# A change to a kernel

A Trainium2 kernel in raw Bass. Each change is traced through the code before it is run; then its result is given, and at the end why.

## The inputs

From the reference program:

~~~python
kernel_name = 'mk_audio_tower_d2_tok_audfeat1024_r4_d2a8c1'
~~~

The reference program's inputs, by name, type and shape:

~~~text
x: float32 [8, 750, 128]
L0_tok_W: float32 [256, 256]
L0_tok_b: float32 [256]
L0_tok_gamma: float32 [256]
L0_tok_beta: float32 [256]
L0_attn_Wq: float32 [256, 1024]
L0_attn_Wk: float32 [256, 1024]
L0_attn_Wv: float32 [256, 1024]
L0_attn_Wo: float32 [1024, 256]
L0_attn_bo: float32 [256]
L0_ffn_router_w: float32 [256, 4]
L0_ffn_router_b: float32 [4]
L0_ffn_w1: float32 [4, 256, 1024]
L0_ffn_w3: float32 [4, 256, 1024]
L0_ffn_w2: float32 [4, 1024, 256]
L1_attn_phazor_real: float32 [256]
L1_attn_phazor_imag: float32 [256]
L1_attn_phazor_init_real: float32 [256]
L1_attn_phazor_init_imag: float32 [256]
L1_attn_last_conv_real: float32 [256]
L1_attn_last_conv_imag: float32 [256]
L1_ffn_w_gate: float32 [768, 256]
L1_ffn_w_up: float32 [768, 256]
L1_ffn_w_down: float32 [256, 768]
~~~

## The kernel

This version passes the check below. Parts that the changes do not touch are left out, as marked.

~~~python
from contextlib import ExitStack
import numpy as np
import concourse.bass as bass
from concourse import mybir
from concourse.alu_op_type import AluOpType as ALU
F32 = mybir.dt.float32
F32R = mybir.dt.float32r
BF16 = mybir.dt.bfloat16
ACT = mybir.ActivationFunctionType
AX_X = mybir.AxisListType.X
AX_XY = mybir.AxisListType.XY
P = 128
# ... lines 13 to 15 left out
TOK = -(-TIME // PATCH) * (FREQ // PATCH)
# ... lines 17 to 19 left out
HEADS, HEAD = 16, 64
INNER = HEADS * HEAD
PAIRS = HEADS // 2
# ... lines 23 to 44 left out
TABLES = ("x_parts", "rope_sin", "attn_bo", "x_rows", "mask", "ident_b", "mask_f", "ident_f", "router_w", "router_bias",
# ... lines 46 to 54 left out
def tokens_in(nc, psum, a, consts, ident, vec, decay, first, weights, h0_rows, x_dram, tables, cos, made):
    ctx, sb, sem = scopes(nc, made)
    with ctx:
# ... lines 58 to 94 left out
        with nc.Block() as block:
            @block.sync
            def _(sp):
# ... lines 98 to 105 left out
                for dst, src in ((cos, a["c_cos"]), (tables["rope_sin"][:], a["c_sin"]), (tables["mask_f"][:], a["c_mask"]),
# ... lines 107 to 156 left out
            def _(act):
# ... lines 158 to 183 left out
                def keep(b):
# ... lines 185 to 188 left out
                    act.activation(kept_in(b, 0), psum[:, 4 + 2 * u:6 + 2 * u, 0:TOK], ACT.Copy).then_inc(x_high, 1)
                def split_high(i):
                    act.wait_ge(arrived[i], 16)
                    act.activation(weights[i][0], staged[i][:], ACT.Copy).then_inc(w_high, 1)
# ... lines 193 to 251 left out
                    dve.tensor_copy(tables["before"][:], tables["before_f"][:])
                    dve.tensor_copy(tables["slot_base"][:], moe_const(tables["moe_consts"], "region"))
                    dve.tensor_copy(tables["mask"][:], tables["mask_f"][:])
# ... lines 255 to 315 left out
            def _(pool):
                def affine(b):
                    t = h[:, b % 3, :, :]
                    wide = lambda i: per_col[:, i:i + 1, :].broadcast_to((P, T, DIM))
                    pool.wait_ge(h_scaled, b + 1)
                    pool.tensor_tensor(t, t, wide(1), ALU.mult).then_inc(h_gained, 1)
                    pool.wait_ge(h_gained, b + 1)
                    pool.tensor_tensor(t, t, wide(2), ALU.add).then_inc(h_made, 1)
                def split_low(i):
                    high, low = weights[i]
                    pool.wait_ge(w_high, i + 1)
                    pool.tensor_tensor(low[:, cut:cols], staged[i][:, cut:cols], high[:, cut:cols].bitcast(F32),
                                       ALU.subtract).then_inc(w_low_pool, 1)
                for b in range(3):
                    pool.memset(h[:, b, 2, :], 0.0).then_inc(cleared, 1)
                pool.wait_ge(rows_in, 16)
                for i in range(BATCH + 1):
                    if here(i):
                        affine(i)
                    if 0 <= i - SPLIT_FROM - 1 < len(matrices):
                        split_low(i - SPLIT_FROM - 1)
TILE_SLOTS = 384
BLOCKS = TILE_SLOTS // P
CAPACITY = -(-TOKENS // TILE_SLOTS) * TILE_SLOTS
EXPERT_TILES = (2 * TOKENS - EXPERTS) // TILE_SLOTS + EXPERTS
CHUNKS = FFN // P
CHUNK_COLS = 4 * P + DIM
ROW = DIM + EXPERTS + 4
GATES_AT, ID_AT = DIM, DIM + EXPERTS
ALL_TILES = BATCH * TILES
MOE_CONSTS = {"ties": EXPERTS * EXPERTS, "upto": EXPERTS * EXPERTS, "region": EXPERTS, "expert": EXPERTS,
              "fills": CAPACITY // TILE_SLOTS, "tile": EXPERT_TILES, "tile_row": EXPERT_TILES}
MOE_COLS = sum(MOE_CONSTS.values())
def moe_const(t, name):
    at = 0
    for n, width in MOE_CONSTS.items():
        if n == name:
            return t[:, at:at + width]
        at += width
def token_rows(dram, b):
    at = b * TOK
    return (dram[at:at + 2 * P, :].rearrange("(k p) c -> p k c", p=P), dram[at + 2 * P:at + TOK, :])
RAW_CHUNKS, EARLY_CHUNKS, AHEAD_ROWS = 4, 2, 4
SHARED_COLS = 5 * TOK + 2 * (3 * P + TOK)
def attention(nc, psum, h0_rows, x_dram, weights, a, consts, ident, x_slots, h_rows, onehot, where, shared, raw_w, w_in,
              scattered, tables, made):
    ctx, sb, sem = scopes(nc, made)
    with ctx:
        T = TILES
        x, sin, bo, rows, mask, ident_b, _, _, w, bias, cm, ids, _, before, ones_b, base = (tables[n] for n in TABLES)
        wq, wk, wv = ([w.rearrange("p (c n) -> p c n", c=2) for w in weights[n]] for n in range(3))
# ... lines 367 to 373 stand in the diff
        row_sum = sb("row_sum", [P, 2, 4])
        inv_sum = sb("inv_sum", [P, 2, 2, TILES])
        inv_wide = sb("inv_wide", [P, 2, TILES, P])
        inv_rows = sb("inv_rows", [P, TOK])
        PROBS_AT = [0, P, 3 * P]
        probs = shared[:, 5 * TOK:SHARED_COLS].rearrange("p (u n) -> p u n", u=2)
        pt = [sb(f"pt_{part}", [P, 2, 2, TOK], F32R) for part in ("high", "low")]
        o = [sb(f"o_{part}", [P, PAIRS, TOK], F32R) for part in ("high", "low")]
        resid = sb("resid", [P, T, DIM])
        h = sb("attn_h", [P, T, DIM])
        xt = sb("router_x", [P, 2, TOK])
        holder = sb("holder", [P, 2 * PAIRS])
        stats = sb("row_stats", [P, T, 6])
        moments = sb("row_moments", [P, T, 2])
        std = sb("row_std", [P, T])
        rstd = sb("row_rstd", [P, T])
        shift = sb("row_shift", [P, T])
        odds = sb("odds", [P, 2, T, EXPERTS])
        top = sb("odds_top", [P, T])
        gt = sb("odds_gt", [P, T, EXPERTS, EXPERTS])
        eq = sb("odds_eq", [P, T, EXPERTS, EXPERTS])
        rank = sb("rank", [P, T, EXPERTS])
        chosen = sb("chosen", [P, 2, T, EXPERTS], BF16)
        total = sb("odds_total", [P, T])
        slot = sb("slot", [P, T, EXPERTS])
        slot_sum = sb("slot_sum", [P, T])
        slots = sb("slots", [P, 2, 2, T])
        slots_u = sb("slots_u", [P, 2, 2, T], mybir.dt.uint32)
        fill = sb("fill", [P, EXPERTS, CAPACITY // TILE_SLOTS])
        count = sb("tile_count", [P, EXPERTS])
        upto = sb("upto", [P, EXPERTS, EXPERTS])
        ends = sb("tile_ends", [P, EXPERTS])
        past = sb("past", [P, EXPERT_TILES, EXPERTS])
        owner = sb("owner", [P, EXPERT_TILES])
        start_of = sb("start_of", [P, EXPERT_TILES])
        place = sb("place", [P, 2, EXPERT_TILES])
        slots_cleared = sem("slots_cleared")
        (summed, std_made, rstd_made, x_made, x_turned, xt_kept, logits_made, odds_read, shifted, odds_made,
         chosen_made, prefix_made, prefix_read, gates_made, slots_made, bo_added, table_made, step_made, h_stored) = (
            sem(f"route_{n}") for n in
            "summed std_made rstd_made x_made x_turned xt_kept logits_made odds_read shifted odds_made "
# ... lines 415 to 427 stand in the diff
        ROUTE_X, ROUTE_LOGITS, ROUTE_PREFIX = (3, 4), 5, 7
        SCATTER_AT = {5: ((0, 0), (0, 1)), 7: ((1, 0),), 9: ((1, 1),), 11: ((2, 0),), 13: ((2, 1),)}
        LEAD = 3
        TILE_ORDER = (2, 0, 1)
        VALUE_ORDER = (2, 0, 1)
        three = ((0, 0), (0, 1), (1, 0))
        swap = [i ^ 1 for i in range(32)]
        def score_bank(par, it):
            if it == 2:
                return psum[0:TILE_ROWS[2], 2 + par, 0:TOK]
            return psum[:, par, P * it:P * it + P * (it + 1)]
        def both_scores(it):
            if it == 2:
                return psum[0:TILE_ROWS[2], 2:4, 0:TOK]
            return psum[:, 0:2, P * it:P * it + P * (it + 1)]
        def probs_t(j):
            return (0, 0, TOK) if j == 0 else (1, 0, TOK - P) if j == 1 else (1, TOK - P, TOK - 2 * P)
        def turned_inverse(it):
            return psum[:, (BANK_PT, BANK_PT + 1, BANK_O)[it], TOK:TOK + TILE_ROWS[it]]
        def padded(part, t, half):
            rows = v[part][0:TILE_ROWS[t], t, 4 * half:4 * half + 4, :]
            return rows.rearrange("p c (k n) -> p c k n", k=3)[:, :, 0:3:2, :]
        def values_bank(t, half):
            return psum[0:TILE_ROWS[t], 2 * t + half, :].rearrange("p (c k n) -> p c k n", c=4, k=2)
        def out_bank(b, t):
            at = ((0, 1, 2) if b == LAST else (6, 7, 6))[t]
            return psum[0:TILE_ROWS[t], at, 0:DIM]
        def turned_bank(b, c):
            return psum[:, (4 + c) if b == LAST else BANK_PROJ, 0:TOK]
        def logits(b):
            return psum[:, 3 if b == LAST else BANK_PROJ, 0:T * EXPERTS].rearrange("p (t e) -> p t e", e=EXPERTS)
        def prefix(b):
            return psum[:, BANK_O if b == LAST else BANK_PROJ, 0:(T + 1) * EXPERTS].rearrange("p (t e) -> p t e", e=EXPERTS)
        const = lambda name: moe_const(cm, name)
        with nc.Block(no_gpsimd_drain=True) as block:
            @block.sync
            def _(sp):
                for b in range(BATCH + 1):
                    if b:
                        sp.wait_ge(out_kept, T * b)
                    if b < BATCH:
                        many, few = token_rows(h0_rows, b)
                        sp.dma_start(resid[:, 0:2, :], many).then_inc(resid_in, 16)
                        sp.dma_start(resid[0:TILE_ROWS[2], 2, :], few).then_inc(resid_in, 16)
                    if b:
                        many, few = token_rows(h_rows, b - 1)
                        sp.dma_start(many, h[:, 0:2, :]).then_inc(h_stored, 16)
                        sp.dma_start(few, h[0:TILE_ROWS[2], 2, :]).then_inc(h_stored, 16)
                    if b == 0:
                        sp.dma_start(h_rows[TOKENS:TOKENS + TILE_SLOTS, :],
                                     a["c_slots"][0:TILE_SLOTS, 0:DIM]).then_inc(slots_cleared, 16)
                        for e in range(EXPERTS):
                            sp.dma_start(x_slots[e * CAPACITY:(e + 1) * CAPACITY, :],
                                         a["c_slots"]).then_inc(slots_cleared, 16)
                    if b + 2 < BATCH:
                        sp.wait_ge(proj_made, 2 * PAIRS * (b + 1))
                        sp.dma_start(x[:, b % 2, :, :, :].bitcast(F32),
                                     x_dram[:, :, :, tokens_of(b + 2)]).then_inc(x_loaded[b % 2], 16)
                sp.wait_ge(table_made, 1)
                e = sp.value_load(where[0:1, 0, 0:1], min_val=0, max_val=EXPERTS - 1)
                for f in range(EARLY_CHUNKS):
                    sp.dma_start(raw_w[:, f, :], a["experts"][bass.ds(e, 1), f, :, :]
                                 .rearrange("e p c -> p (e c)")).then_inc(w_in[f], 16)
                sp.wait_ge(slots_cleared, 16 * (EXPERTS + 1))
                sp.wait_ge(h_stored, 32 * BATCH)
            @block.tensor
            def _(pe):
                pe.sem_inc(scores_made, CR_SCORES)
                pe.sem_inc(turned, CR_TURN)
                pe.sem_inc(mixed, CR_MIX)
                pe.wait_ge(cleared, CLEARED)
                def seventh_read(engine, b, c):
                    for at, cc in enumerate(ROUTE_X):
                        if cc == c:
                            engine.wait_ge(xt_kept, 2 * (b - 1) + at + 1)
                    if c == ROUTE_LOGITS:
                        engine.wait_ge(odds_read, b)
                    if c == ROUTE_PREFIX and b == LAST:
                        engine.wait_ge(prefix_read, b)
                def project(b, n):
                    c, k = n % (2 * PAIRS) // 2, n % 2
# ... lines 509 to 515 stand in the diff
                        pe.wait_ge(prefix_read, b - 1)
                    if 2 * LEAD <= n and b:
                        seventh_read(pe, b, (n - 1) // 2 - LEAD)
                    wqk = (wq, wk)[k]
                    for i, (hw, hx) in enumerate(three):
                        for half in range(2):
                            last = pe.matmul(psum[:, BANK_PROJ, 0:TOK], wqk[hw][:, half, P * c:P * (c + 1)],
                                             x[:, m % 2, hx, half, :], start=(i == half == 0),
                                             stop=(i == 2 and half == 1))
                    last.then_inc(proj_made, 1)
                def scores(b, c):
                    pe.wait_ge(exp_made, 16 * b + 2 * c + CR_EXP)
                    for it in range(TILES):
                        ni = TILE_ROWS[it]
                        for half in range(2):
                            for par in range(2):
                                r = slice(HEAD * par, HEAD * (par + 1))
                                pe.matmul(score_bank(par, it)[:, P * it:P * it + ni], ident_b[r, half, 0:ni],
                                          mask[r, half, 0:ni], start=(it != 1 and half == 0), stop=False,
                                          skip_group_check=True)
                    pe.wait_ge(qk_ready, 16 * b + 2 * c + 2 + CR_QK)
                    for it in TILE_ORDER:
                        ni = TILE_ROWS[it]
                        nj = P * it + ni
                        for i, (hq, hk) in enumerate(three):
                            for par in range(2):
                                r = slice(HEAD * par, HEAD * (par + 1))
                                last = pe.matmul(score_bank(par, it), qk[hq][r, c % 2, 0, P * it:P * it + ni],
                                                 qk[hk][r, c % 2, 1, 0:nj], start=False, stop=(i == 2),
                                                 skip_group_check=True)
                        if it != 0:
                            last.then_inc(scores_made, 1)
                def turn(b, h):
                    pe.wait_ge(exp_made, 16 * b + h + 1 + CR_EXP)
                    pe.wait_ge(pt_ready, 16 * b + h + CR_PT)
                    if h % 2 == 0 and 16 * b + h:
                        pe.wait_ge(inv_kept, 2 * (8 * b + h // 2) - 1)
                    for j in range(TILES):
                        bank, col, _ = probs_t(j)
                        for it in range(j, TILES):
                            ni, nj = TILE_ROWS[it], TILE_ROWS[j]
                            at, src = col + P * (it - j), PROBS_AT[it] + P * j
                            last = pe.transpose(psum[0:nj, BANK_PT + bank, at:at + ni],
                                                probs[0:ni, h % 2, src:src + nj], ident[0:ni, 0:ni])
                    if h % 2:
                        pe.wait_ge(inv_spread, 8 * b + h // 2 + 1)
                        last = turn_inverse(b, h // 2, (0, 1))
                    last.then_inc(turned, 1)
                def turn_inverse(b, c, tiles):
                    for it in tiles:
                        ni = TILE_ROWS[it]
                        last = pe.transpose(turned_inverse(it), inv_wide[0:ni, c % 2, it, :], ident[0:ni, 0:ni])
                    return last
                def mix(b, h):
                    c, par = h // 2, h % 2
                    pe.wait_ge(pt_ready, 16 * b + h + 1 + CR_PT)
                    if par == 0:
                        pe.wait_ge(o_ready, 8 * b + c + CR_O)
# ... lines 574 to 596 left out
                def output(b, t, pairs=range(PAIRS)):
                    n = TILE_ROWS[t]
                    for i, (hw, ho) in enumerate(three):
                        for c in pairs:
                            last = pe.matmul(out_bank(b, t), o[ho][:, c, P * t:P * t + n], wo[hw][:, c, :],
                                             start=(i == c == 0), stop=(i == 2 and c == PAIRS - 1),
                                             skip_group_check=True)
                    if pairs[-1] == PAIRS - 1:
                        last.then_inc(out_made, 1)
                def turn_rows(b, c):
                    pe.wait_ge(x_made, T * (b + 1))
                    for k in range(T):
                        n = TILE_ROWS[k]
                        last = pe.transpose(turned_bank(b, c)[:, P * k:P * k + n], rows[0:n, b % 2, k, P * c:P * (c + 1)],
                                            ident[0:n, 0:n])
                    last.then_inc(x_turned, 1)
                def logit(b):
                    pe.wait_ge(xt_kept, 2 * (b + 1))
                    for k in range(T):
                        n = TILE_ROWS[k]
                        for c in range(2):
                            last = pe.matmul(logits(b)[0:n, k, :], xt[:, c, P * k:P * k + n], w[:, c, :],
                                             start=(c == 0), stop=(c == 1))
                    last.then_inc(logits_made, 1)
                def ahead_of(b):
                    pe.wait_ge(chosen_made, b + 1)
                    for k in range(T + 1):
                        some = range(min(k + 1, T))
                        for j in some:
                            n = TILE_ROWS[j]
                            m = TILE_ROWS[k] if k < T else P
                            last = pe.matmul(prefix(b)[0:m, k, :], (before if j == k else ones_b)[0:n, 0:m],
                                             chosen[0:n, b % 2, j, :], start=(j == 0), stop=(j == some[-1]))
                    last.then_inc(prefix_made, 1)
                def route(b, c):
                    if c in ROUTE_X:
                        turn_rows(b, ROUTE_X.index(c))
                    if c == ROUTE_LOGITS:
                        logit(b)
                    if c == ROUTE_PREFIX and b == LAST - 1:
                        ahead_of(b)
                def step(b, c, more):
                    turn(b, 2 * c)
                    ahead = 2 * (c + LEAD)
                    if more or ahead < 2 * PAIRS:
                        project(b, ahead)
                    if c == 0:
                        pe.wait_ge(v_low, 6 * (b + 1))
                    if c + 1 < PAIRS:
                        scores(b, c + 1)
                    elif more:
                        scores(b + 1, 0)
                    else:
                        pe.wait_ge(exp_made, 16 * BATCH + CR_EXP)
                        pe.wait_ge(o_ready, 8 * b + c + CR_O)
                        output(b, 0, range(c))
# ... lines 653 to 661 stand in the diff
                    if more or ahead < 2 * PAIRS:
                        project(b, ahead + 1)
                    elif c + 1 == PAIRS:
                        output(b, 2, range(c))
                    mix(b, 2 * c + 1)
                def begin(b):
                    pe.wait_ge(pt_ready, 16 * b + CR_PT)
                    if b:
                        pe.wait_ge(inv_kept, 16 * b - 1)
                    values(b, (2,))
# ... lines 672 to 678 stand in the diff
                    if b >= 2:
                        pe.wait_ge(out_kept, T * (b - 1) + 2)
                        ahead_of(b - 2)
                    pe.wait_ge(exp_made, 16 * b + 2 + CR_EXP)
                    values(b, (0, 1))
                    pe.wait_ge(v_low, 6 * b + 2)
                for n in range(2 * LEAD):
                    project(0, n)
                scores(0, 0)
                for b in range(BATCH):
                    begin(b)
                    for c in range(PAIRS):
                        step(b, c, b < LAST)
                pe.wait_ge(o_ready, 8 * BATCH + CR_O)
                for t in range(T):
                    output(LAST, t, range(PAIRS - 1, PAIRS))
                pe.wait_ge(pt_ready, 16 * BATCH + CR_PT)
                pe.wait_ge(inv_kept, 16 * BATCH - 1)
                turn_rows(LAST, 0)
                turn_rows(LAST, 1)
                logit(LAST)
                ahead_of(LAST)
# ... lines 701 to 706 stand in the diff
                    act.wait_ge(scores_made, 16 * b + 2 * c - 2 + CR_SCORES)
                    act.activation(qk[0][:, c % 2, n % 2, :], rotated[:, n % AHEAD_ROWS, :], ACT.Copy).then_inc(qk_high, 1)
                def exps(b, h, tiles):
                    act.wait_ge(turned, 16 * b + h + 1)
                    for it in tiles:
                        act.wait_ge(max_made, 16 * b + 2 * (h // 2) + (1 if it == 2 else 2))
                        ni, at = TILE_ROWS[it], PROBS_AT[it]
                        last = act.activation(probs[0:ni, h % 2, at:at + P * it + ni], score_bank(h % 2, it),
                                              ACT.Exp, bias=neg_max[0:ni, h % 2, it:it + 1],
                                              accum_out=row_sum[0:ni, h % 2, it:it + 1])
                    if it == 1:
                        last.then_inc(exp_made, 1)
                def turned_high(b, h):
                    act.wait_ge(turned, 16 * b + h + 1 + CR_TURN)
                    act.wait_ge(mixed, 16 * b + h + 1)
                    act.activation(pt[0][:, h % 2, :, :], psum[:, BANK_PT:BANK_PT + 2, 0:TOK],
                                   ACT.Copy).then_inc(pt_high, 1)
                def spread_inverses(b, c):
                    act.wait_ge(inv_made, 8 * b + c + 1)
                    act.activation(inv_wide[:, c % 2, :, :].rearrange("p t (u n) -> p u t n", u=2),
                                   inv_sum[:, c % 2, :, :].rearrange("p u (t o) -> p u t o", o=1)
                                   .broadcast_to((P, 2, TILES, HEAD)), ACT.Copy).then_inc(inv_spread, 1)
                def out_high(b, c):
                    act.wait_ge(o_scaled, 8 * b + c + 1)
                    act.activation(o[0][:, c, :], psum[:, BANK_O, 0:TOK], ACT.Copy).then_inc(o_high, 1)
                def deviation(b):
                    act.wait_ge(summed, T * (b + 1))
                    act.activation(std[:], moments[:, :, 1], ACT.Sqrt,
                                   bias=consts[:, EPS_LN:EPS_LN + 1]).then_inc(std_made, 1)
                def scale_rows(b, tiles):
                    act.wait_ge(rstd_made, b + 1)
                    if b >= 2:
                        act.wait_ge(scattered[b % 2], 32 * T * (b // 2))
                    for k in tiles:
                        n = TILE_ROWS[k]
                        act.activation(rows[0:n, b % 2, k, 0:DIM], h[0:n, k, :], ACT.Identity,
                                       scale=rstd[0:n, k:k + 1], bias=shift[0:n, k:k + 1]).then_inc(x_made, 1)
                def keep_turned(b, c):
                    act.wait_ge(x_turned, 2 * b + c + 1)
                    if b:
                        act.wait_ge(logits_made, b)
                    act.activation(xt[:, c, :], turned_bank(b, c), ACT.Copy).then_inc(xt_kept, 1)
                def odds_exp(b):
                    act.wait_ge(shifted, b + 1)
                    act.activation(odds[:, b % 2, :, :], odds[:, b % 2, :, :], ACT.Exp).then_inc(odds_made, 1)
                def begin(b):
                    for at, t in enumerate(VALUE_ORDER):
                        for half in range(2):
                            act.wait_ge(v_made, 6 * b + 2 * at + half + 1)
                            act.wait_ge(mixed, 16 * b + CR_MIX)
                            act.activation(padded(0, t, half), values_bank(t, half), ACT.Copy).then_inc(v_high, 1)
                        if b and at == 1:
                            deviation(b - 1)
                def step(b, c, more):
                    ahead = 2 * (c + LEAD)
                    projects = more or ahead < 2 * PAIRS
# ... lines 763 to 768 stand in the diff
                        keep_turned(b - 1, ROUTE_X.index(c))
                    turned_high(b, 2 * c + 1)
                    if more or c + 1 < PAIRS:
                        exps(b, 2 * c + 2, (0, 1))
                        exps(b, 2 * c + 3, TILE_ORDER)
                    if more or ahead <= 2 * PAIRS:
                        qk_split(b, ahead - 1)
                    if projects:
                        qk_split(b, ahead)
                    if more or c + 1 < PAIRS:
                        spread_inverses(b, c + 1)
                    if b and c < T:
                        scale_rows(b - 1, (c,))
                    if c + 1 == PAIRS:
                        out_high(b, c)
                    if b and c == ROUTE_LOGITS:
# ... lines 785 to 790 stand in the diff
                exps(0, 1, TILE_ORDER)
                spread_inverses(0, 0)
                qk_split(0, 2 * LEAD - 2)
                for b in range(BATCH):
                    begin(b)
                    for c in range(PAIRS):
                        step(b, c, b < LAST)
                deviation(LAST)
                scale_rows(LAST, range(T))
                keep_turned(LAST, 0)
                keep_turned(LAST, 1)
                odds_exp(LAST)
            @block.gpsimd
            def _(pool):
                pool.sem_inc(rot_made, CR_ROT)
                pool.sem_inc(qk_ready, CR_QK)
                def qk_split(b, n):
                    c, k = n // 2 % 2, n % 2
                    pool.wait_ge(qk_high, 16 * b + n + 1)
                    pool.tensor_tensor(qk[1][:, c % 2, k, :], rotated[:, n % AHEAD_ROWS, :],
                                       qk[0][:, c % 2, k, :].bitcast(F32), ALU.subtract).then_inc(qk_ready, 1)
                def scatter(b, pieces):
                    u = b % 2
                    if b == 0:
                        pool.wait_ge(slots_cleared, 16 * (EXPERTS + 1))
                    pool.wait_ge(slots_made, b + 1)
                    pool.wait_ge(gates_made, b + 1)
                    pool.wait_ge(x_made, T * (b + 1))
                    for k, j in pieces:
                        n = TILE_ROWS[k]
                        pool.indirect_dma_start(
                            x_slots, bass.IndirectOffsetOnAxis(ap=slots_u[0:n, u, j, k:k + 1], axis=0),
                            rows[0:n, u, k, :], None).then_inc(scattered[u], 16)
                for part in range(2):
# ... lines 825 to 836 stand in the diff
                        if b >= 2 and n in SCATTER_AT:
                            scatter(b - 2, SCATTER_AT[n])
                qk_split(LAST, 2 * PAIRS - 1)
                for b in (LAST - 1, LAST):
                    scatter(b, [(k, j) for k in range(T) for j in range(2)])
                for u in range(2):
                    pool.wait_ge(scattered[u], 16 * T * BATCH)
# ... lines 844 to 850 stand in the diff
                dve.memset(neg_max[:], 0.0).then_inc(cleared, 1)
                dve.memset(moments[:], 1.0).then_inc(cleared, 1)
# ... lines 853 to 865 stand in the diff
                        if it != 1:
                            dve.wait_ge(scores_made, 16 * b + 2 * c + (1 if it == 2 else 2) + CR_SCORES)
                        last = dve.tensor_reduce(neg_max[0:ni, :, it], both_scores(it), AX_X, ALU.max, negate=True)
                        if it != 0:
                            last.then_inc(max_made, 1)
                def inverses(b, c):
                    dve.wait_ge(exp_made, 16 * b + 2 * c + 2 + CR_EXP)
                    dve.reciprocal(inv_sum[:, c % 2, :, :], row_sum[:, :, 0:TILES]).then_inc(inv_made, 1)
                def keep_inverse(b, c):
                    dve.tensor_copy(inv_rows[:, 0:2 * P].rearrange("p (t n) -> p t n", t=2),
                                    psum[:, BANK_PT:BANK_PT + 2, TOK:TOK + P]).then_inc(inv_kept, 1)
                def scale_out(b, c):
                    dve.wait_ge(mixed, 16 * b + 2 * c + 2 + CR_MIX)
                    dve.tensor_copy(inv_rows[:, 2 * P:TOK], turned_inverse(2)).then_inc(inv_kept, 1)
                    dve.wait_ge(inv_kept, 2 * (8 * b + c + 1))
                    dve.tensor_tensor(psum[:, BANK_O, 0:TOK], psum[:, BANK_O, 0:TOK], inv_rows[:], ALU.mult).then_inc(o_scaled, 1)
                def turned_low(b, h):
                    dve.wait_ge(pt_high, 16 * b + h + 1)
                    dve.tensor_tensor(pt[1][:, h % 2, :, :], psum[:, BANK_PT:BANK_PT + 2, 0:TOK],
                                      pt[0][:, h % 2, :, :].bitcast(F32), ALU.subtract).then_inc(pt_ready, 1)
                def out_low(b, c):
                    dve.wait_ge(o_high, 8 * b + c + 1)
                    dve.tensor_tensor(o[1][:, c, :], psum[:, BANK_O, 0:TOK],
                                      o[0][:, c, :].bitcast(F32), ALU.subtract).then_inc(o_ready, 1)
                done = [0]
                def link(ins):
                    done[0] += 1
                    ins.then_inc(step_made, 1)
                    dve.wait_ge(step_made, done[0])
                def add_bo(b):
                    dve.wait_ge(resid_in, 32 * (b + 1))
                    n = TILE_ROWS[2]
                    dve.tensor_tensor(resid[:, 0:2, :], resid[:, 0:2, :],
                                      bo[:].rearrange("p (o n) -> p o n", o=1).broadcast_to((P, 2, DIM)), ALU.add)
                    dve.tensor_tensor(resid[0:n, 2, :], resid[0:n, 2, :], bo[0:n, :], ALU.add).then_inc(bo_added, 1)
                def residual(b, t):
                    n = TILE_ROWS[t]
                    dve.wait_ge(out_made, T * b + t + 1)
                    if t == 0:
                        dve.wait_ge(bo_added, b + 1)
                        if b:
                            dve.wait_ge(h_stored, 32 * b)
                            dve.wait_ge(x_made, T * b)
                    dve.tensor_tensor(h[0:n, t, :], out_bank(b, t), resid[0:n, t, :], ALU.add).then_inc(out_kept, 1)
                def stat(b):
                    u = b % 2
                    dve.wait_ge(out_kept, T * (b + 1))
                    for k in range(T):
                        last = dve.bn_stats(stats[0:TILE_ROWS[k], k, :], h[0:TILE_ROWS[k], k, :])
                    link(last)
                    for k in range(T):
                        dve.bn_aggr(moments[0:TILE_ROWS[k], k, :], stats[0:TILE_ROWS[k], k, :]).then_inc(summed, 1)
# ... lines 918 to 1011 left out
                def step(b, c, more):
                    ahead = 2 * (c + LEAD)
                    projects = more or ahead < 2 * PAIRS
# ... lines 1015 to 1017 left out
                    if projects:
                        swap_pairs(b, ahead)
                    if c + 1 < PAIRS:
# ... lines 1021 to 1029 left out
                    if more or c + 1 < PAIRS:
                        inverses(b, c + 1)
                    if projects:
                        swap_pairs(b, ahead + 1)
                    scale_out(b, c)
                    if c + 1 == PAIRS:
# ... lines 1036 to 1040 left out
                for n in range(2 * LEAD):
# ... lines 1042 to 1044 left out
                for b in range(BATCH):
                    begin(b)
                    for c in range(PAIRS):
# ... lines 1048 to 1058 left out
def expert_tiles(nc, psum, a, x_slots, h_rows, onehot, where, raw, w_in, added, ident, vec, first, turn, feed, up_gate, down,
                 spent, made):
    ctx, sb, sem = scopes(nc, made)
    with ctx:
# ... lines 1063 to 1108 left out
        with nc.Block(no_gpsimd_drain=True) as block:
            @block.sync
            def _(sp):
# ... lines 1112 to 1124 left out
                for i in range(N):
                    e = sp.value_load(where[0:1, 0, i:i + 1], min_val=0, max_val=EXPERTS - 1)
                    for f in range(CHUNKS):
# ... lines 1128 to 1130 left out
                        if g >= EARLY_CHUNKS:
                            sp.dma_start(raw[:, g % RAW, :], a["experts"][bass.ds(e, 1), f, :, :]
# ... lines 1133 to 1194 left out
            def split_high(act, g):
# ... lines 1196 to 1198 left out
                act.activation(w[0][:, g % RING, :], raw[:, g % RAW, :], ACT.Copy).then_inc(w_high, 1)
# ... lines 1200 to 1202 left out
            def _(act):
                def keep_high(i, c):
# ... lines 1205 to 1208 left out
                    act.activation(dst[0], src, ACT.Copy).then_inc(x_high, 1)
                def keep_out(i):
# ... lines 1211 to 1214 left out
                    act.activation(y[:, i % 2, 1, :], psum[:, BANK_DOWN + 1, 0:DIM], ACT.Copy,
# ... lines 1216 to 1222 left out
                for g in range(last_chunk):
# ... lines 1224 to 1231 left out
                    act.activation(act_hl[0][:, g % 2, :], act_f[:, g % 2, :], ACT.Copy).then_inc(high_made, 1)
# ... lines 1233 to 1236 left out
                    if f == WKEEP_AT and group_of(i, 1) is not None:
                        n = group_of(i, 1)
                        act.wait_ge(wq_turned, n + 1)
                        act.activation(group_dst(n, 0), psum[:, BANK_TURN, 0:GROUP * P].rearrange("p (k n) -> p k n", k=GROUP),
                                       ACT.Copy).then_inc(wq_high, 1)
# ... lines 1242 to 1349 left out
            def _(pool):
                def split_low(g):
                    pool.wait_ge(w_high, g + 1)
                    pool.tensor_tensor(w[1][:, g % RING, :], raw[:, g % RAW, :], w[0][:, g % RING, :].bitcast(F32),
# ... lines 1354 to 1375 left out
def recurrence(nc, psum, norm, peaks, h_rows, late_rows, consts, ident, vec, decay, turn, feed, spent, made):
    ctx, sb, sem = scopes(nc, made)
    with ctx:
# ... lines 1379 to 1408 left out
        with nc.Block() as block:
# ... lines 1410 to 1471 left out
            def _(act):
# ... lines 1473 to 1486 left out
                def keep_join(b):
                    if b >= 2:
                        act.wait_ge(stored[b % 2], 32 * (b // 2))
                    for k in range(T):
                        act.wait_ge(join_made, T * b + min(T, k // 2 * 2 + 2))
                        act.activation(joined[0:TILE_ROWS[k], b % 2, k, :], join_bank(b, k), ACT.Copy).then_inc(join_kept, 1)
# ... lines 1493 to 1507 left out
                def keep_norm(b):
                    act.wait_ge(y_turned, b + 1)
                    act.activation(norm[:, :, tokens_of(b)], psum[:, BANK_N:BANK_N + 2, 0:TOK], ACT.Copy).then_inc(norm_kept, 1)
# ... lines 1511 to 1527 left out
            def _(dve):
# ... lines 1529 to 1589 left out
                dve.sem_inc(prepared, 1)
# ... lines 1591 to 1632 left out
QCHUNKS = QFFN // P
# ... lines 1634 to 1649 left out
def quantised_ffn(nc, psum, norm, up, peaks_x, a, consts, ident, up_gate, down, late_rows, out):
# ... lines 1651 to 1653 left out
    with ctx:
# ... lines 1655 to 1659 left out
        shared = sb("q_shared", [P, 2, QCHUNKS, TOK])
        sig = shared[:].rearrange("p u c n -> p (u c) n").rearrange("p (r c) n -> p r c n", r=RING)
        q = shared[:, :, 0:HALVES, :]
        ints = shared[:].rearrange("p u c n -> p (u c n)").bitcast(mybir.dt.int16) \
            .rearrange("p (u c n) -> p u c n", u=RING, n=TOK)
        sig_low = shared[:].rearrange("p u c n -> p (u c n)").bitcast(mybir.dt.uint16) \
# ... lines 1666 to 1696 left out
        with nc.Block() as block:
# ... lines 1698 to 1773 left out
            def _(act):
# ... lines 1775 to 1778 left out
                def keep(m):
# ... lines 1780 to 1788 left out
                    act.activation(dst, psum[:, c, 0:TOK], ACT.Copy, scale=S_X).then_inc(kept, 1)
# ... lines 1790 to 1798 left out
                def round_up(k):
# ... lines 1800 to 1803 left out
                    act.activation(ints[:, k % RING, :, :], up[:, late_slot(k), :, :], ACT.Copy,
                                   scale=I_UP).then_inc(up_rounded, 1)
                def scale_act(k):
                    t = tokens_of(order[k])
                    act.activation(gate_low[:, :, t], gate[:, :, t], ACT.Copy, scale=I_ACT).then_inc(act_scaled, 1)
                def high_product(i):
# ... lines 1810 to 1813 left out
                    act.activation(prod_high[:, n % 2, :, lo:hi], shared[:, n % 2, :, lo:hi], ACT.Identity,
# ... lines 1815 to 1839 left out
            def _(dve):
# ... lines 1841 to 1901 left out
                def round_product(i):
# ... lines 1903 to 1905 left out
                    dve.tensor_scalar(shared[:, n % 2, :, lo:hi], gate[:, :, TOK * n + lo:TOK * n + hi], I_OUT, MAGIC,
                                      ALU.mult, ALU.add).then_inc(p_made, 1)
                def low_product(i):
                    n, lo, hi = pieces[i]
                    dve.wait_ge(p_high, i + 1)
                    dve.scalar_tensor_tensor(prod_low[:, n % 2, :, lo:hi], shared[:, n % 2, :, lo:hi], MAGIC,
# ... lines 1912 to 1958 left out
def audio_tower(nc, a, out):
    with ExitStack() as ctx:
        psum = ctx.enter_context(nc.psum_tensor("psum", [P, 8, BANK], F32))
# ... lines 1962 to 1984 left out
        shared = early.enter_context(nc.sbuf_tensor("expert_raw", [P, SHARED_COLS], F32, side="right"))
        raw_w = shared[:, 0:RAW_CHUNKS * CHUNK_COLS].rearrange("p (f n) -> p f n", f=RAW_CHUNKS)
# ... lines 1987 to 1989 left out
        with ExitStack() as attn:
# ... lines 1991 to 1995 left out
            tokens_in(nc, psum, a, consts, ident, vec, decay, first, weights, h0_rows, x_dram, tables,
                      shared[:, 4 * TOK:5 * TOK], front_sems)
            attention(nc, psum, h0_rows, x_dram, weights, a, consts, ident, x_slots, h_rows, onehot, where, shared,
# ... lines 1999 to 2015 left out
def constants():
# ... lines 2017 to 2026 left out
    cos = (np.cos(angle).T[pair] * scale).astype(np.float32)
    sin = (np.sin(angle).T[pair] * sign * scale).astype(np.float32)
# ... lines 2029 to 2038 left out
    before = np.triu(np.ones((P, P), np.float32), 1)
    halves = lambda x: np.tile(x.reshape(2, HEAD, P).transpose(1, 0, 2), (2, 1, 1)).astype(np.float32)
    return {"c_moe": moe, "c_ids": ids, "c_slots": slots, "c_before": before, "c_ident_halves": halves(np.eye(P)), "c_cos": cos, "c_sin": sin, "c_mask": halves(np.where(behind, NEG, 0.0)),
# ... lines 2042 to 2072 left out
~~~

## The check

Each version is built for the chip and then run in the instruction-level simulator with its race detector on. The run must end, and the outputs must be finite and agree with the reference within bounds. A version can fail by a data race, a semaphore race, a deadlock, NaN or inf, wrong values, a read of memory that it has not written, or a refusal by the build. The simulator fills memory that was never written with NaN and refuses most reads of bytes that still belong to an earlier tile.

## Change 1, to the kernel above

~~~diff
--- before.py
+++ after.py
@@ -367,7 +367,7 @@
         wo = [w.rearrange("p (c n) -> p c n", c=PAIRS) for w in weights[3]]
         v = [sb(f"v_{part}", [P, TILES, PAIRS, 3 * HEAD], F32R) for part in ("high", "low")]
         qk = [sb(f"qk_{part}", [P, 2, 2, TOK], F32R) for part in ("high", "low")]
-        swapped = shared[:, 0:AHEAD_ROWS * TOK].rearrange("p (u n) -> p u n", u=AHEAD_ROWS)
+        raw, swapped = (shared[:, 2 * TOK * i:2 * TOK * (i + 1)].rearrange("p (u n) -> p u n", u=2) for i in range(2))
         rotated = sb("rotated", [P, AHEAD_ROWS, TOK])
         cos = shared[:, 4 * TOK:5 * TOK]
         neg_max = sb("neg_max", [P, 2, 4])
@@ -415,13 +415,13 @@
             "chosen_made prefix_made prefix_read gates_made slots_made bo_added table_made step_made h_stored".split())
         x_loaded = [sem(f"attn_x_loaded{u}") for u in range(2)]
         (resid_in, cleared, v_made, v_high, v_low, proj_made,
-         cos_made, swap_made, rope_made, rot_made, qk_high, qk_ready, scores_made, max_made, exp_made,
+         proj_read, swap_made, rope_made, rot_made, qk_high, qk_ready, scores_made, max_made, exp_made,
          inv_made, inv_spread, inv_kept, o_scaled, turned, pt_high, pt_ready, mixed, o_high, o_ready, out_made, out_kept) = (
             sem(n) for n in
             "resid_in cleared v_made v_high v_low proj_made "
-            "cos_made swap_made rope_made rot_made qk_high qk_ready scores_made max_made exp_made "
+            "proj_read swap_made rope_made rot_made qk_high qk_ready scores_made max_made exp_made "
             "inv_made inv_spread inv_kept o_scaled turned pt_high pt_ready mixed o_high o_ready out_made out_kept".split())
-        CR_COS, CR_ROT, CR_SCORES, CR_EXP, CR_TURN, CR_PT, CR_MIX, CR_O, CR_QK = 1, 2, 4, 1, 2, 1, 2, 1, 2
+        CR_READ, CR_ROT, CR_SCORES, CR_EXP, CR_TURN, CR_PT, CR_MIX, CR_O, CR_QK = 1, 2, 4, 1, 2, 1, 2, 1, 2
         CLEARED = 6
         BANK_PROJ, BANK_O, BANK_PT = 7, 6, 4
         LAST = BATCH - 1
@@ -509,7 +509,7 @@
                     m = b + n // (2 * PAIRS)
                     if n % (2 * PAIRS) == 0 and m >= 2:
                         pe.wait_ge(x_loaded[m % 2], 16 * (m // 2))
-                    pe.wait_ge(cos_made, 16 * b + n + CR_COS)
+                    pe.wait_ge(proj_read, 16 * b + n + CR_READ)
                     if n == 2 * LEAD and b:
                         pe.wait_ge(out_kept, T * (b - 1) + 2)
                     if n == 2 * LEAD and b >= 2:
@@ -653,9 +653,9 @@
                         output(b, 1, range(c))
                     if b:
                         if more or ahead < 2 * PAIRS:
-                            pe.wait_ge(cos_made, 16 * b + ahead + 1 + CR_COS)
+                            pe.wait_ge(proj_read, 16 * b + ahead + 1 + CR_READ)
                         else:
-                            pe.wait_ge(cos_made, 16 * (b + 1) + CR_COS)
+                            pe.wait_ge(proj_read, 16 * (b + 1) + CR_READ)
                         route(b - 1, c)
                     turn(b, 2 * c + 1)
                     mix(b, 2 * c)
@@ -672,7 +672,7 @@
                     if b:
                         pe.wait_ge(o_ready, 8 * b + CR_O)
                         output(b - 1, 0)
-                        pe.wait_ge(cos_made, 16 * b + 2 * LEAD + CR_COS)
+                        pe.wait_ge(proj_read, 16 * b + 2 * LEAD + CR_READ)
                         output(b - 1, 1)
                         pe.wait_ge(out_kept, T * (b - 1) + 1)
                         output(b - 1, 2)
@@ -701,6 +701,11 @@
             @block.scalar
             def _(act):
                 act.sem_inc(exp_made, CR_EXP)
+                act.sem_inc(proj_read, CR_READ)
+                def raw_copy(b, n):
+                    act.wait_ge(proj_made, 16 * b + n + 1)
+                    act.wait_ge(rot_made, 16 * b + n + 1)
+                    act.activation(raw[:, n // 2 % 2, :], psum[:, BANK_PROJ, 0:TOK], ACT.Copy).then_inc(proj_read, 1)
                 def qk_split(b, n):
                     c = n // 2
                     act.wait_ge(rot_made, 16 * b + n + 1 + CR_ROT)
@@ -763,6 +768,8 @@
                     turned_high(b, 2 * c)
                     if c:
                         out_high(b, c - 1)
+                    if projects:
+                        raw_copy(b, ahead)
                     if more or c + 1 < PAIRS:
                         exps(b, 2 * c + 2, (2,))
                     if b and c in ROUTE_X:
@@ -785,6 +792,8 @@
                         odds_exp(b - 1)
                 act.wait_ge(cleared, CLEARED)
                 for n in range(2 * LEAD):
+                    if n % 2 == 0:
+                        raw_copy(0, n)
                     if 0 < n < 2 * LEAD - 1:
                         qk_split(0, n - 1)
                 exps(0, 0, TILE_ORDER)
@@ -825,12 +834,17 @@
                     pool.memset(v[part].rearrange("p t c (k n) -> p (t c) k n", k=3)[:, :, 1, :].bitcast(F32), 0.0).then_inc(cleared, 1)
                 for b in range(BATCH):
                     for n in range(2 * PAIRS):
-                        k = n % AHEAD_ROWS
-                        pool.wait_ge(swap_made, 16 * b + n + 1)
-                        pool.tensor_tensor(swapped[:, k, :], swapped[:, k, :], sin[:], ALU.mult).then_inc(rope_made, 1)
-                        pool.wait_ge(cos_made, 16 * b + n + 1 + CR_COS)
-                        pool.wait_ge(rope_made, 16 * b + n + 1)
-                        pool.tensor_tensor(rotated[:, k, :], rotated[:, k, :], swapped[:, k, :],
+                        k, m = n % AHEAD_ROWS, 16 * b + n
+                        if n % 2 == 0:
+                            pool.wait_ge(proj_read, m + 1 + CR_READ)
+                            pool.wait_ge(qk_ready, m - 1 + CR_QK)
+                            pool.tensor_tensor(rotated[:, k, :], raw[:, n // 2 % 2, :], cos[:], ALU.mult).then_inc(rope_made, 1)
+                        pool.wait_ge(swap_made, m + 1)
+                        pool.tensor_tensor(swapped[:, n % 2, :], swapped[:, n % 2, :], sin[:], ALU.mult).then_inc(rope_made, 1)
+                        if n % 2:
+                            pool.wait_ge(proj_read, m + 1 + CR_READ)
+                        pool.wait_ge(rope_made, m + 1 + m // 2 + 1)
+                        pool.tensor_tensor(rotated[:, k, :], rotated[:, k, :], swapped[:, n % 2, :],
                                            ALU.add).then_inc(rot_made, 1)
                         if n or b:
                             qk_split(b, n - 1)
@@ -844,7 +858,6 @@
             @block.vector
             def _(dve):
                 dve.sem_inc(pt_ready, CR_PT)
-                dve.sem_inc(cos_made, CR_COS)
                 dve.sem_inc(o_ready, CR_O)
                 dve.memset(row_sum[:], 1.0).then_inc(cleared, 1)
                 dve.memset(psum[:, BANK_PT:BANK_PT + 2, 0:TOK], 0.0).then_inc(cleared, 1)
@@ -853,13 +866,18 @@
                 dve.wait_ge(cleared, CLEARED)
                 def swap_pairs(b, n):
                     m, k = 16 * b + n, n % AHEAD_ROWS
+                    if n % 2 == 0:
+                        dve.wait_ge(proj_read, m + 1 + CR_READ)
+                        dve.memset(holder[:, n % (2 * PAIRS):n % (2 * PAIRS) + 1], 0.0)
+                        dve.stream_shuffle(swapped[:, 0, :], raw[:, n // 2 % 2, :], swap).then_inc(swap_made, 1)
+                        return
                     dve.wait_ge(proj_made, m + 1)
                     if m >= AHEAD_ROWS:
-                        dve.wait_ge(rot_made, m - AHEAD_ROWS + 1 + CR_ROT)
+                        dve.wait_ge(rot_made, m - 1 + CR_ROT)
                         dve.wait_ge(qk_ready, m - AHEAD_ROWS + 1 + CR_QK)
                     dve.memset(holder[:, n % (2 * PAIRS):n % (2 * PAIRS) + 1], 0.0)
-                    dve.stream_shuffle(swapped[:, k, :], psum[:, BANK_PROJ, 0:TOK], swap).then_inc(swap_made, 1)
-                    dve.tensor_tensor(rotated[:, k, :], psum[:, BANK_PROJ, 0:TOK], cos[:], ALU.mult).then_inc(cos_made, 1)
+                    dve.stream_shuffle(swapped[:, 1, :], psum[:, BANK_PROJ, 0:TOK], swap).then_inc(swap_made, 1)
+                    dve.tensor_tensor(rotated[:, k, :], psum[:, BANK_PROJ, 0:TOK], cos[:], ALU.mult).then_inc(proj_read, 1)
                 def maxima(b, c):
                     for it in TILE_ORDER:
                         ni = TILE_ROWS[it]
~~~

### Trace

1. Hunks in order.
   - `swapped` shrinks from 4 rows to 2. `raw` (2 rows) takes `shared[:, 0:2*TOK]` and `swapped` takes `2*TOK:4*TOK`.
   - Semaphore `cos_made` becomes `proj_read`, and `CR_COS` becomes `CR_READ` = 1.
   - PE waits in `project`, `step` and `begin` are renamed.
   - ACT gains the credit `sem_inc(proj_read, 1)` and `raw_copy`, which reads bank 7 and writes `raw`.
   - ACT calls `raw_copy` in `step` and, for even n, in the prologue.
   - Pool computes `rotated = raw*cos` for even n, scales `swapped[:, n % 2]`, and takes new `rope_made` counts.
   - DVE loses its `cos_made` credit. `swap_pairs` splits: even n shuffles from `raw`, odd n shuffles from bank 7 into `swapped[:, 1]`.

2. Layout and operands. `raw` ends at 2·TOK, `swapped` at 4·TOK, and `cos` starts at `4 * TOK`, so nothing overlaps and no space is added. Pool's new operands are `rotated`, `raw` and `cos`, all in SBUF; the Trainium skill bars GpSimd from PSUM, and none is there. ACT reads PSUM and writes F32 to SBUF. Legal.

3. Does `proj_read`, raised by two engines, let a wait be met by the wrong increment? Project n waits `16 * b + n + CR_READ`. Project 0 needs 1, the credit. `raw_copy(0,0)` waits `proj_made` 1 and brings `proj_read` to 2. Project 1 needs 2; DVE swap 1 waits `proj_made` 2 and raises it to 3. Project 2 needs 3, then ACT raises it to 4. Every increment follows a projection that waited for all earlier increments, so ACT and DVE alternate strictly. The credit comes before ACT's first copy in the same stream. The count closes.

4. `rope_made` counts. At m=0 Pool adds 2 (raw product and sin product), and the wait is 0+1+0+1 = 2. At m=1 it adds one, total 3, and the wait is 1+1+0+1 = 3. At m=2 the total is 5, and the wait is 2+1+1+1 = 5. At m=3 the total is 6, and the wait is 3+1+1+1 = 6. All increments are Pool's own. The wait also covers the `rotated` product before the even add, which matters because the skill's GPSIMD page says consecutive Pool instructions are no barrier between cores.

5. Reuse of `raw`. Row `n // 2 % 2` returns after four projections. `raw_copy(4)` waits `rot_made` >= 5; with `CR_ROT` = 2 that is three adds, through index 2. Index 0's product and shuffle both precede add 0, through `rope_made` and `swap_made`. Closed. For n=2 the wait is 3, which means add 0 only.

6. Reuse of `rotated`. Even m: Pool waits `qk_ready` >= m-1+2, so split m-2 is done; the row was last used by m-4. ACT's read of that row precedes its `qk_high`, which precedes Pool's subtract. Odd m >= 4: DVE waits `qk_ready` for m-4. Closed.

7. Reuse of `swapped`, even row. At m=2 DVE overwrites `swapped[:, 0]`. It waits `proj_read` >= 4, which needs `raw_copy(0,2)`, which waited `rot_made` >= 3, meaning add 0 finished. Add 0 is the last reader of row 0. In general `raw_copy(m)` waits for add m-2, exactly the previous user. Closed.

8. Reuse of `swapped`, odd row. At m=1 the shuffle fills row 1; Pool scales it in place and reads it in add 1. The next writer is m=3. The new wait `dve.wait_ge(rot_made, m - 1 + CR_ROT)` would cover add m-2, but it stands under `if m >= AHEAD_ROWS`, and AHEAD_ROWS is 4 because `n % AHEAD_ROWS` goes over four rows of `rotated`. With m=3 the test is false, so the wait is skipped. Previously row 3 was a fresh row at m=3; now it is row 1 again. Does some other chain order it?

9. Chain into the m=3 shuffle.
   - DVE waits `proj_made` >= 4, so project 3 is done.
   - Project 3 waited `proj_read` >= 4, so `raw_copy(0,2)` is done.
   - That copy waited `proj_made` >= 3 and `rot_made` >= 3. The Pool credit is 2, so 3 means add 0 alone.
   - Before it, ACT ran `qk_split(0,0)`, which waits `rot_made` >= 0+1+2 = 3, again add 0. `qk_split(0,1)`, which would wait 4, comes after `raw_copy(0,2)` in the prologue loop.
   - Project 2 waited `proj_read` >= 3, DVE's own product at m=1, which does not depend on Pool's work.
   - DVE's m=2 shuffle waits `proj_read` 4, the same chain.
   
   No printed link reaches add 1, nor even the in-place sin product at n=1.

10. Concrete interleaving. Pool at n=1 needs `swap_made` 2, then scales row 1, then adds. Nothing holds DVE at m=3 until that ends. Pool has three tensor products for n=0 to finish before it starts n=1, while PE, ACT and DVE can go through projections 2 and 3 once add 0 is done. The DVE prologue body at lines 1042 to 1044 is left out, so an extra wait there cannot be excluded; the printed `swap_pairs` holds none for m=3.

11. Later odd trips. At m=5 the wait is `rot_made` >= 6, four adds, through index 3: correct. At m=7 it is 8, through index 5: correct. At b=1, n=1, m=17 it is 18, through index 15: correct. Only m=3 is exposed.

12. Deadlock check of a middle step. In `step(0,0)` ahead is 6. PE issues turn(0,0), then project 6, which needs `proj_read` 7 (index 5, done by DVE). ACT's `raw_copy(0,6)` needs `proj_made` 7 and `rot_made` 7, add 4. Add 4 needs Pool past `qk_split(0,2)`, which needs ACT's split 2 from the prologue; that is issued. In later steps `raw_copy(ahead)` needs add ahead-2, and Pool then needs ACT splits no later than ahead-3, issued in the preceding step. No cycle appears. In the last batch `projects` turns false where PE stops projecting, and the tail wait `16 * (b + 1) + CR_READ` equals all 16 reads plus the credit.

13. PSUM bank 7. On even n only ACT reads it and releases it by its increment; on odd n DVE reads it twice and releases it on the second read. PE's next write waits. No bank conflict.

14. Weighing. The counts, the layout and the steady state hold. The one fault is the first reuse of `swapped[:, 1, :]`: the DVE shuffle at m=3 against Pool's product and add at n=1, because the guard `m >= AHEAD_ROWS` fits four rows and the buffer has two. It lies in the prologue, so it comes first, and it depends on no schedule as an ordering gap. The forecast is a data race.

Verdict before the run: it fails with a data race (chance of passing: 9 in 100).

### Result

The version failed with a data race.

~~~text
RaceCondition: Single-core race (core 0)
WRITE(expert_raw) without proper synchronization with prior op READ(expert_raw) which is Pool instruction #35, but this WRITE is only synchronized with Pool instructions through #33.
Prior Instruction I-10256 :  PL TensorTensor wait:S[rope_made]>=3 out=[dt.float32@rotated_set+376:[[1504, 128], [1, 376]]] in=[dt.float32@rotated_set+376:[[1504, 128], [1, 376]], dt.float32@expert_raw_set+1128:[[3400, 128], [1, 376]]] op=AluOpType.add  update:S[rot_made]++1
Current Instruction I-11537 : DVE StreamShuffle out=[dt.float32@expert_raw_set+1128:[[3400, 128], [1, 376]]] in=[dt.float32@psum_set+3584:[[4096, 128], [1, 376]]] mask=(1, 0, 3, 2, 5, 4, 7, 6, 9, 8, 11, 10, 13, 12, 15, 14, 17, 16, 19, 18, 21, 20, 23, 22, 25, 24, 27, 26, 29, 28, 31, 30)  update:S[swap_made]++1
~~~

## Trying a fix

Steps 8 to 10 found it: `expert_raw_set+1128` is 3·376, `swapped[:, 1, :]`. Pool #35, waiting `rope_made` 3, is add 1; the DVE shuffle is m=3, covered only through #33, add 0. A repair must apply the printed `rot_made` wait from the first reuse of the row.

~~~diff
--- before.py
+++ after.py
@@ -873,5 +873,5 @@
                         return
                     dve.wait_ge(proj_made, m + 1)
-                    if m >= AHEAD_ROWS:
+                    if m >= 2:
                         dve.wait_ge(rot_made, m - 1 + CR_ROT)
                         dve.wait_ge(qk_ready, m - AHEAD_ROWS + 1 + CR_QK)
~~~

At m=3 DVE now waits `rot_made` >= 4, the credit of 2 plus adds 0 and 1, so the last reader of row 1 is finished. The `qk_ready` wait under the same guard becomes 2, which Pool's credit alone meets. Add 1 needs only `swap_made` 2 and `proj_read` 3, both earlier than this shuffle, so no cycle arises. The remaining risk is a second fault in a later step or in left-out DVE lines. Chance of passing: 87 in 100.

The patched version passed the check.

The run confirms the repair in the simulator; the patched version was not run on a chip. The patch cures the fault. It gives up the overlap of the m=3 shuffle with Pool's sin product and add of n=1, which was the race, and keeps the whole change. "Add 1 needs only `swap_made` 2 and `proj_read` 3" omits `rope_made` 3, which Pool's own products supply, so no cycle follows.

## Why change 1 failed

The deciding rule is the one that the Trainium skill gives on its architecture page: engines run in parallel and are ordered only by semaphores, so a row may be overwritten only after a wait that reaches its last reader. In the kernel before the change `swapped` had four rows, so m=3 had its own row and the guard matched the first reuse, m=4.

On a chip. The overwrite could change what the add reads, so a chip is exposed too. The failing version was not run on one.

The trace in hindsight. Steps 8 to 10 decided it. Two steps slip.

Step 4's counts stand, but its reason does not apply: the hazard on the GPSIMD page is a read of partitions that a different core wrote, and here the products and the add cover the same 128 partitions, so each core reads its own.

Step 10 says "Pool has three tensor products for n=0 to finish before it starts n=1". For n=0 Pool issues two products and one add, and DVE at m=3 is already held until that add is done. The gap does not depend on it.

The failing run settles step 10's doubt over the left-out prologue lines: no wait there orders the pair. Step 12's freedom from deadlock, which rests partly on left-out lines, is borne out in the simulator by the patched version.

To carry over. When a ring buffer is cut to fewer rows, recheck the guard that skips the free-row wait on early trips: it must not skip the wait at the first reuse under the new row count, unless another chain of waits already orders that reuse after the row's last reader. The first reuse should be traced by hand.
